# A change to a kernel

A Trainium2 kernel in raw Bass. Each change is traced through the code before it is run; then its result is given, and at the end why.

## The kernel

This version passes the check below. Parts that the changes do not touch are left out, as marked.

~~~python
from collections import namedtuple
from contextlib import ExitStack, contextmanager
import numpy as np
import concourse.bass as bass
from concourse import mybir
F32 = mybir.dt.float32
F32R = mybir.dt.float32r
BF16 = mybir.dt.bfloat16
I32 = mybir.dt.int32
U8 = mybir.dt.uint8
ALU = mybir.AluOpType
ACT = mybir.ActivationFunctionType
AX_X = mybir.AxisListType.X
P = 128
B, S, D = 8, 112, 512
KC = D // P
T = B * S
NH = 2
HB = B // NH
# ... lines 20 to 26 left out
E_MOE, TOPK, EI = 32, 8, 256
NC = EI // P
NP_ = 3
HP = P // 2
# ... lines 31 to 33 left out
NHC = 2 * NBC
NR = 4
# ... lines 36 to 41 stand in the diff
FFN = 2048
NG = 4
GQ = 8
PW = EW // NP_
# ... lines 46 to 66 left out
NROW = _at
NROW0 = 6 * D
@contextmanager
def semaphores(nc, name):
    taken = []
    def sem(n):
        taken.append(nc.alloc_semaphore(f"{name}_{n}"))
        return taken[-1]
    yield sem
    nc.clear_and_free_semaphores(taken)
    nc.all_engine_barrier()
class Early:
    def __init__(self, srcs, raws, his, los, reuses=False, arrived=None):
        self.srcs, self.raws, self.his, self.los, self.reuses = srcs, raws, his, los, reuses
        self.arrived = arrived
    def add(self, src, raw, hi, lo):
        for pieces, piece in ((self.srcs, src), (self.raws, raw), (self.his, hi), (self.los, lo)):
            pieces.append(piece)
    def load(self, sp, loaded):
        for src, raw in zip(self.srcs, self.raws):
            sp.dma_start(raw, src).then_inc(loaded, 16)
    def split_high(self, act, loaded, hi_done):
# ... lines 89 to 114 stand in the diff
                sp.dma_start(dst, src).then_inc(arrived, 16)
# ... lines 116 to 123 stand in the diff
                    dve.wait_ge(self.first.x_in[b // 2], 16)
                dve.bn_stats(g.stats[:, b, :], src[:, b, :]).then_inc(self.stats_done, 1)
        for b in range(B):
            if self.first:
                dve.wait_ge(self.stats_done, b + 1)
            dve.bn_aggr(mv[:, b, :], g.stats[:, b, :]).then_inc(self.aggr_done, 1)
# ... lines 130 to 164 stand in the diff
        def transposed_high(b):
            act.wait_ge(self.tr_done, b + 1)
            act.activation(g.hT_hi[:, :, b * S:(b + 1) * S], g.bank[b][:, 0:KC * S].rearrange("p (k s) -> p k s", k=KC),
                           ACT.Copy).then_inc(self.hi_done, 1)
        for b in range(2):
            transposed_high(b)
# ... lines 171 to 181 stand in the diff
                                 g.const("ident")[0:S, 0:S])
            t.then_inc(self.tr_done, 1)
def mm3(pe, out, w_hi, w_lo, x_hi, x_lo, first, last):
# ... lines 185 to 187 left out
def project(nc, g, norm, name, w_dram, M, out, weights, bias=None, scale=None, rope=None, value=None, also=None,
            early=None, meanwhile=None, parts=None, spill=None, needs=None):
    with ExitStack() as ctx:
        def sb(n, shape, dt=F32):
            return ctx.enter_context(nc.sbuf_tensor(f"{name}_{n}", shape, dt))
        sem = ctx.enter_context(semaphores(nc, name))
        raw, w_hi, w_lo = weights
        if also:
            also_dram, also_raw, also_all_hi, also_all_lo, also_arrived = also
            AW = also_all_hi.shape[1] // (M // 2)
            also_in, also_hi, also_lo, also_seen = map(sem, ("also_in", "also_hi", "also_lo", "also_seen"))
        if early:
# ... lines 200 to 205 stand in the diff
            cosd = sb("cosd", [P, 4, HT])
            swap_done, sin_done, cos_done = map(sem, ("swap", "sin", "cos"))
        if value:
            v_dram, v_out, heads, hd, v_bias = value
            v_raw = sb("v_raw", [P, KC, D])
            v_hi = sb("v_hi", [P, KC, D], F32R)
# ... lines 212 to 217 stand in the diff
            if M > 4:
# ... lines 219 to 332 left out
        def _(dve):
# ... lines 334 to 369 left out
            if value:
                for b in range(B if heads is not None else 0):
# ... lines 372 to 376 left out
                    elif hd == 16:
# ... lines 378 to 380 left out
                        dve.tensor_copy(dst[:, :, 48:64], src[:, :, 1, :]).then_inc(v_done, 1)
                    elif v_bias is not None:
                        dve.tensor_tensor(v_out[0:S, b, :], src, v_bias, ALU.add).then_inc(v_done, 1)
                    else:
                        dve.tensor_copy(v_out[0:S, b, :], src).then_inc(v_done, 1)
        @block.tensor
        def _(pe):
            def unit(i, u, t):
                r = 2 * u + t
                for k in range(KC):
                    x = mm3(pe, g.bank[r][:, 0:HT], w_hi[:, u, k * P:(k + 1) * P], w_lo[:, u, k * P:(k + 1) * P],
# ... lines 392 to 403 stand in the diff
                    for t in range(NH):
                        pe.wait_ge(out_done, 4 * i + 2 * u + t + 1)
                        unit(i, u, t)
            if value:
                pe.wait_ge(v_lo_done, 1)
                for b in range(B):
                    if b >= 4:
                        pe.wait_ge(v_done, b - 3)
                    for k in range(KC):
                        x = mm3(pe, g.bank[4 + b % 4][0:S, :], g.hT_hi[:, k, b * S:(b + 1) * S],
# ... lines 414 to 420 stand in the diff
    NK = S + 1 if sink is not None else S
    with ExitStack() as ctx:
        def sb(n, shape, dt=F32):
            return ctx.enter_context(nc.sbuf_tensor(f"{name}_{n}", shape, dt))
        sem = ctx.enter_context(semaphores(nc, name))
# ... lines 426 to 428 left out
        top = sb("top", [S, 2, 4, 4])
# ... lines 430 to 438 left out
        ps_s, ps_t, ps_o, ps_y = g.bank[0:4], g.bank[4:6], g.bank[6], g.bank[7]
        (wo_in, q_done, s_done, sr_done, top_done, sub_done, exp_done, t_done, pT_done, pv_done, few_done, rT_mm,
         r_done, oT_done, y_done, add_done, bo_done, sink_set) = map(sem, (
# ... lines 442 to 447 stand in the diff
        def rounds(n):
            if SG == 1:
# ... lines 450 to 456 left out
        def _(pool):
            def subtract(n, j):
# ... lines 459 to 461 left out
                pool.tensor_tensor(p_rows[:, n % 2, j], s_rows[:, n % 2, j],
                                   top[:, n % 2, j, :].unsqueeze(2).broadcast_to([S, 4, NK]), ALU.subtract
                                   ).then_inc(sub_done, 1)
# ... lines 465 to 476 stand in the diff
                if b >= 2:
                    act.wait_ge(s_done, SG * (b - 1))
                for i in range(2):
                    act.activation(q_half[:, b % 2, i], qT[:, :, b * S:(b + 1) * S], ACT.Copy,
                                   scale=halves[:, i:i + 1]).then_inc(q_done, 1)
# ... lines 482 to 512 left out
        def _(dve):
# ... lines 514 to 527 left out
            def heads_out(b):
                dve.wait_ge(pv_done, SG * (b + 1))
                dve.wait_ge(r_done, b + 1)
                if b:
                    dve.wait_ge(y_done, b)
                dve.tensor_tensor(oT[:, :, :], ps_o[:, 0:KC * S].rearrange("p (c s) -> p c s", c=KC), r_T[:, :, :],
                                  ALU.mult).then_inc(oT_done, 1)
            def add(b):
                dve.wait_ge(y_done, b + 1)
                if wo_bias is not None:
                    dve.wait_ge(bo_done, b + 1)
# ... lines 539 to 545 stand in the diff
                dve.wait_ge(sink_set, 1)
# ... lines 547 to 549 left out
            for n in range(N):
# ... lines 551 to 554 left out
                for j in range(4):
                    if n + 2 < N:
                        scale_bias_max(n + 2, j)
# ... lines 558 to 563 stand in the diff
        def _(pe):
            def scores(n):
                b = n // SG
# ... lines 567 to 618 left out
            for n in range(N):
# ... lines 620 to 624 left out
                if n + 1 < N:
                    for j in range(4):
                        turn(n + 1, j)
# ... lines 628 to 634 stand in the diff
    with ExitStack() as ctx:
        def sb(n, shape, dt=F32):
            return ctx.enter_context(nc.sbuf_tensor(f"{name}_{n}", shape, dt))
        sem = ctx.enter_context(semaphores(nc, name))
# ... lines 639 to 641 left out
        kT = sb("kT", [P, 2, KC, S2P])
# ... lines 643 to 650 left out
        if clip:
# ... lines 652 to 654 left out
            stats = sb("stats", [S, 6])
            mv = sb("mv", [S, 2])
            var = sb("var", [S, 1])
            rstd = sb("rstd", [S, 1])
            scaled = sb("scaled", [S, D])
            clip_done, beta_done, st_done, mv_done, var_done, rstd_done, sc_done = map(
                sem, ("clip", "beta", "st", "mv", "var", "rstd", "sc"))
        else:
# ... lines 663 to 667 left out
            one_row = sb("one_row", [P, S], BF16)
# ... lines 669 to 674 stand in the diff
        @block.sync
# ... lines 676 to 682 left out
        def _(pool):
# ... lines 684 to 689 left out
                pool.tensor_tensor(rstd[:, :], var[:, :], g.const("power")[0:S, 0:1], ALU.pow).then_inc(rstd_done, 1)
# ... lines 691 to 702 left out
            for b in range(B):
                if clip:
# ... lines 705 to 709 left out
                    if b + 2 < B:
# ... lines 711 to 721 stand in the diff
                pool.tensor_copy(r_wide[:, :, :], r_den[:, :].unsqueeze(2).broadcast_to([S, H, HD])
# ... lines 723 to 749 left out
        def _(dve):
# ... lines 751 to 812 left out
            def add(b):
                dve.wait_ge(rows_done, b + 1)
                if clip:
# ... lines 816 to 819 left out
                    dve.tensor_scalar(var[:, :], mv[:, 1:2], 1e-5, None, ALU.add).then_inc(var_done, 1)
                    dve.scalar_tensor_tensor(scaled[:, :], y_rows[:, :], mv[:, 0:1], norm.gamma,
                                             ALU.subtract, ALU.mult).then_inc(sc_done, 1)
                else:
                    dve.tensor_tensor(x[:, b, :], x[:, b, :], y_rows[:, :], ALU.add).then_inc(add_done, 1)
            def finish(b):
                if clip:
                    dve.wait_ge(sc_done, b + 1)
                    dve.wait_ge(rstd_done, b + 1)
                    dve.wait_ge(beta_done, b + 1)
# ... lines 830 to 836 stand in the diff
                for j in range(4):
# ... lines 838 to 840 left out
                if b:
                    rows_of(b - 1)
# ... lines 843 to 848 stand in the diff
                for j in range(8, 12):
# ... lines 850 to 856 left out
            def max_batch(b):
# ... lines 858 to 869 left out
                for h in range(4, 8):
                    top(b, h)
                if b:
# ... lines 873 to 878 stand in the diff
                turned(b, 6)
# ... lines 880 to 894 left out
                    max_batch(b)
# ... lines 896 to 901 stand in the diff
        @block.tensor
        def _(pe):
            def project_part(b, at, to):
# ... lines 905 to 1046 left out
def group_attention(nc, g, name, x2, q, kT, v_parts, weights, wq_dram, wo_dram, rope, causal, refill):
    N = NG * B
# ... lines 1049 to 1052 left out
    scale = float(P) ** -0.5
    with ExitStack() as ctx:
        def sb(n, shape, dt=F32):
            return ctx.enter_context(nc.sbuf_tensor(f"{name}_{n}", shape, dt))
        sem = ctx.enter_context(semaphores(nc, name))
# ... lines 1058 to 1065 left out
        top = sb("top", [S, 2, 4])
# ... lines 1067 to 1367 left out
def moe(nc, g, name, x, x_back, x2, w, wr_dram, bias, consts_dram, w_dram, rows_dram, sums_dram):
    with ExitStack() as ctx:
        def sb(n, shape, dt=F32):
            return ctx.enter_context(nc.sbuf_tensor(f"{name}_{n}", shape, dt))
        sem = ctx.enter_context(semaphores(nc, name))
# ... lines 1373 to 1391 left out
        mv = sb("mv", [S, B, 2])
        ms = sb("ms", [S, B])
        rrms = sb("rrms", [S, B])
# ... lines 1395 to 1397 left out
        before = sb("before", [S, S], BF16)
# ... lines 1399 to 1403 left out
        first = sb("first", [S, E_MOE])
        place = sb("place", [S, B, TOPK])
        blk = sb("blk", [S, B, TOPK])
        row = sb("row", [S, B, TOPK])
# ... lines 1408 to 1429 left out
        rows = [sb(f"slot_rows{i}", [P, HR]) for i in range(NR - 1)]
# ... lines 1431 to 1448 left out
        halves = (slice(0, HP), slice(HP, P))
# ... lines 1450 to 1458 left out
        (zero_set, c16_done, aggr_done, sq_done, ms_done, rrms_done, y_done, tr_done, hT_done, x_done) = map(sem, (
            "zero", "c16", "aggr", "sq", "ms", "rrms", "y", "tr", "hT", "x"))
# ... lines 1461 to 1534 left out
            pool.tensor_tensor(rrms[:, :], ms[:, :], g.const("power")[0:S, :], ALU.pow).then_inc(rrms_done, 1)
# ... lines 1536 to 1693 left out
                dve.tensor_scalar(over[:, :], mconst("halves")[0:E_MOE], nb[:, 0:1], None, ALU.is_lt).then_inc(nb_step, 1)
# ... lines 1695 to 1762 left out
            dve.tensor_copy(before[:, :], mconst("before")[0:S]).then_inc(c16_done, 1)
# ... lines 1764 to 2011 left out
def experts(nc, g, norm, name, w_dram, E, acc, weights, shares_dram=None):
    U = NH * NC
    DT = NH * KC
    with ExitStack() as ctx:
        def sb(n, shape, dt=F32):
            return ctx.enter_context(nc.sbuf_tensor(f"{name}_{n}", shape, dt))
        sem = ctx.enter_context(semaphores(nc, name))
# ... lines 2019 to 2023 left out
        share = sb("share", [P, 2, T]) if shares_dram is not None else None
        ps_g, ps_u, ps_d = g.bank[0:2], g.bank[2:4], g.bank[4:8]
        (raw_in, hi_done, lo_done, gu_done, silu_done, prod_done, sh_done, ah_done, al_done, d_done, acc_done,
# ... lines 2027 to 2032 stand in the diff
            n = (E - 2) // 2
# ... lines 2034 to 2100 left out
        def _(dve):
# ... lines 2102 to 2107 left out
            def unit(e, n):
                t, c = divmod(n, NC)
                dve.wait_ge(silu_done, U * e + n + 1)
                dve.tensor_tensor(prod[:, c, :], ps_u[c][:, 0:HT], silu[:, c, :], ALU.mult).then_inc(prod_done, 1)
                dve.wait_ge(ah_done, U * e + n + 1)
                dve.tensor_tensor(a_lo[:, t, c, :], prod[:, c, :], a_hi[:, t, c, :].bitcast(F32),
                                  ALU.subtract).then_inc(al_done, 1)
            def body(e, slot, first, last):
                unit(e, 0)
                if not first:
                    add(e - 1, 1)
                unit(e, 1)
                unit(e, 2)
                add(e, 0)
                unit(e, 3)
            norm.vector(dve)
            dve.sem_inc(prod_done, PR0)
            dve.sem_inc(acc_done, AC0)
            dve.memset(acc[:, :, :], 0.0).then_inc(zero, 1)
            dve.wait_ge(zero, 1)
            each_expert(dve, body)
            add(E - 1, 1)
        @block.tensor
        def _(pe):
# ... lines 2132 to 2141 left out
            def down(e, slot, t):
                pe.wait_ge(al_done, U * e + NC * (t + 1))
                for f in range(KC):
                    n = DT * e + KC * t + f
                    pe.wait_ge(acc_done, n + 1)
                    for c in range(NC):
                        at = slice(2 * KC * EI + c * D + f * P, 2 * KC * EI + c * D + (f + 1) * P)
                        y = mm3(pe, ps_d[f][:, 0:HT], w_hi[:, slot, at], w_lo[:, slot, at], a_hi[:, t, c, :],
                                a_lo[:, t, c, :], c == 0, c == NC - 1)
# ... lines 2151 to 2160 stand in the diff
                if first:
                    pe.wait_ge(norm.lo_done, B)
# ... lines 2163 to 2169 stand in the diff
def add_back(nc, g, name, x, acc, out=None):
    with semaphores(nc, name) as sem, nc.Block() as block:
# ... lines 2172 to 2197 left out
def transposed(nc, g, name):
    with nc.sbuf_tensor(f"{name}_hT_hi", [P, KC, T], F32R) as hi, nc.sbuf_tensor(f"{name}_hT_lo", [P, KC, T], F32R) as lo:
        g.hT_hi, g.hT_lo = hi, lo
        yield
# ... lines 2202 to 2207 left out
def program(nc, a, out):
    with ExitStack() as ctx:
        def sb(n, shape, dt=F32):
            return ctx.enter_context(nc.sbuf_tensor(n, shape, dt))
        g = Shared()
        g.bank = [ctx.enter_context(nc.psum_tensor(f"bank{i}", [P, 512], F32)) for i in range(8)]
        consts = sb("consts", [P, NCONST])
        rows = sb("late_rows", [P, NROW - NROW0])
        pvec = sb("pvec", [P, 16])
        x_at = (nc.sbuf_base + 31) // 32 * 32
        x = sb("x", [S, B, D])
        g.const = lambda n: consts[:, CONSTS[n][0]:CONSTS[n][0] + CONSTS[n][1]]
        def row(n):
            at, width = ROWS[n]
            return rows0[:, at:at + width] if at < NROW0 else rows[:, at - NROW0:at - NROW0 + width]
        g.row = row
        x_mask = sb("x_mask", [CW, B * CK], I32)
        x_high = sb("x_high", [CW, B * CK])
        y_mask = sb("y_mask", [CW, B * CK], U8)
# ... lines 2227 to 2232 stand in the diff
        loaded = nc.alloc_semaphore("loaded")
        ready = nc.alloc_semaphore("ready")
        x_spilled = nc.dram_tensor("x_spilled", (S, B, D), F32).ap()
# ... lines 2236 to 2241 stand in the diff
        pvec_in, consts_in = nc.alloc_semaphore("pvec_in"), nc.alloc_semaphore("consts_in")
        pair_in = [nc.alloc_semaphore(f"x_in{i}") for i in range(B // 2)]
        first = First(loads=[(x[:, 2 * i:2 * i + 2, :], a["x"][2 * i:2 * i + 2].rearrange("b s d -> s b d"), pair_in[i])
                             for i in range(B // 2)] + [(consts[:, :], a["consts"], consts_in)],
                      x_in=pair_in, consts_in=consts_in)
        small_loads = [(pvec[:, :], a["pvec"], pvec_in), (x_mask[:, :], a["x_mask"], loaded), (y_mask[:, :], a["y_mask"], loaded),
                       (rows0[:, :], a["rows"][0:NROW0].partition_broadcast(P), loaded),
                       (rows[:, :], a["rows"][NROW0:NROW].partition_broadcast(P), loaded)]
        def small_parts(dve):
            dve.memset(g.ones[:, :], 1.0).then_inc(ready, 1)
# ... lines 2252 to 2258 left out
        def weight_pair(st, name):
            return tuple(st.enter_context(nc.sbuf_tensor(f"{name}_{n}", [P, 2, KC * P], dt))
                         for n, dt in (("raw", F32), ("w_hi", F32R), ("w_lo", F32R)))
        def first_pair(w_dram, weights, reuses=False):
            return Early([w_dram[u] for u in range(2)], *([w[:, u, :] for u in range(2)] for w in weights), reuses)
# ... lines 2264 to 2266 left out
        def expert_weights(st, name):
            return (st.enter_context(nc.sbuf_tensor(f"{name}_raw", [P, EW], F32)),
                    st.enter_context(nc.sbuf_tensor(f"{name}_w_hi", [P, 2, EW], F32R)),
                    st.enter_context(nc.sbuf_tensor(f"{name}_w_lo", [P, 2, EW], F32R)))
        def first_expert(w_dram, weights):
            raw, w_hi, w_lo = weights
            pieces = [slice(i * PW, (i + 1) * PW) for i in range(NP_)]
            return Early([w_dram[0, :, at] for at in pieces], [raw[:, at] for at in pieces],
                         [w_hi[:, 0, at] for at in pieces], [w_lo[:, 0, at] for at in pieces])
        with ExitStack() as st:
            qk = st.enter_context(nc.sbuf_tensor("a_qk", [P, 2 * KC, T], F32))
# ... lines 2278 to 2290 stand in the diff
            kv_lo = st.enter_context(nc.sbuf_tensor("x_kv_lo", [P, 2, KC, D], F32R))
            context = context_parts(st, "x")
# ... lines 2293 to 2330 stand in the diff
            qk = st.enter_context(nc.sbuf_tensor("b_qk", [P, 2 * KC, T], F32))
            v = st.enter_context(nc.sbuf_tensor("b_v", [S, B, 2 * D], F32))
            bias = st.enter_context(nc.sbuf_tensor("b_bias", [S, 32, S], F32))
            with transposed(nc, g, "b"), ExitStack() as w:
                weights = weight_pair(w, "b")
                y_mask_row = w.enter_context(nc.sbuf_tensor("y_mask_row", [P, B * S2], U8))
# ... lines 2337 to 2375 stand in the diff
    return np.ascontiguousarray(w.reshape(k, P, m, P).transpose(2, 1, 0, 3).reshape(m, P, k * P))
def by_partition(w):
    return np.ascontiguousarray(w.reshape(-1, P, w.shape[1]).transpose(1, 0, 2))
# ... lines 2379 to 2400 left out
        at = np.arange(P) % half
# ... lines 2402 to 2409 left out
        to = np.arange(P)
# ... lines 2411 to 2418 left out
    at = np.arange(P)
# ... lines 2420 to 2423 left out
    put_m("halves", np.tile(np.arange(T // HP)[None, :] * HP, (P, 1)).astype(np.float32))
# ... lines 2425 to 2459 left out
    for n, src in (("x_wq", "L0_xattn_Wq"), ("y_wq", "L1_xattn_wq")):
# ... lines 2461 to 2463 left out
    for n, src in (("x_wo", "L0_xattn_Wo"), ("y_wo", "L1_xattn_wo"), ("y_wg", "L1_xattn_wg")):
        o[n] = by_partition(i[src].T)
    for n, src in (("x_mask", "mask_BxS2_ik0"), ("y_mask", "mask_BxS2_bk0")):
# ... lines 2467 to 2480 left out
~~~

## The check

Each version is built for the chip and then run in the instruction-level simulator with its race detector on. The run must end, and the outputs must be finite and agree with the reference within bounds. A version can fail by a data race, a semaphore race, a deadlock, NaN or inf, wrong values, a read of memory that it has not written, or a refusal by the build. The simulator fills memory that was never written with NaN and refuses most reads of bytes that still belong to an earlier tile.

## Change 1, to the kernel above

~~~diff
--- before.py
+++ after.py
@@ -36,6 +36,9 @@
 TAIL = 10
 RING = 5
 FRONT = 5
+SBUF_TOP = 229344
+ROWS_AT = SBUF_TOP - 4 * B * D
+GATE_AT = ROWS_AT - 4 * B * D
 TROWS = (T // P + 1) * P
 HR = D + E_MOE
 EW = 2 * KC * EI + NC * D
@@ -89,26 +92,61 @@
         act.wait_ge(loaded, 16 * len(self.raws))
         for raw, hi in zip(self.raws, self.his):
             act.activation(hi, raw, ACT.Copy).then_inc(hi_done, 1)
+    def split_one_low(self, dve, n, hi_done, lo_done):
+        dve.wait_ge(hi_done, n + 1)
+        dve.tensor_tensor(self.los[n], self.raws[n], self.his[n].bitcast(F32), ALU.subtract).then_inc(lo_done, 1)
     def split_low(self, pool, hi_done, lo_done):
         for n, (raw, hi, lo) in enumerate(zip(self.raws, self.his, self.los)):
             pool.wait_ge(hi_done, n + 1)
             pool.tensor_tensor(lo, raw, hi.bitcast(F32), ALU.subtract).then_inc(lo_done, 1)
 class Norm:
-    def __init__(self, ctx, nc, g, name, src, kind, eps2=0.0, w=None, keep=None, early=None, ahead=(), first=None):
-        def sb(n, shape):
-            return ctx.enter_context(nc.sbuf_tensor(f"{name}_{n}", shape, F32))
-        sem = ctx.enter_context(semaphores(nc, name))
-        self.g, self.src, self.kind, self.eps2, self.w, self.early, self.ahead, self.first = (
-            g, src, kind, eps2, w, early, ahead, first)
-        self.h = keep if keep is not None else sb("h", [S, B, D])
-        self.y = self.h if kind == "ln" else sb("y", [S, B, D])
-        self.mv, self.var, self.rstd, self.ssq, self.ms, self.rrms = (
-            sb(n, s) for n, s in (("mv", [S, B, 2]), ("var", [S, B]), ("rstd", [S, B]), ("ssq", [S, B]), ("ms", [S, B]),
-                                  ("rrms", [S, B])))
+    def __init__(self, nc, g, name, src, kind, eps2=0.0, w=None, keep=None, rows=None, ready=0):
+        self.stack = ExitStack()
+        sem = self.stack.enter_context(semaphores(nc, name))
+        self.g, self.src, self.kind, self.eps2, self.w, self.ready = g, src, kind, eps2, w, ready
+        self.front = ready or HB
+        self.y = rows
+        self.h = keep if kind == "ln_rms" else rows
+        self.mv, self.var, self.rstd, self.ssq, self.ms, self.rrms = g.norm
+        self.ahead, self.first = (), None
         (self.stats_done, self.aggr_done, self.var_done, self.rstd_done, self.h_done, self.ssq_done, self.ms_done,
          self.rrms_done, self.y_done, self.tr_done, self.hi_done, self.lo_done, self.early_in, self.early_hi,
          self.early_lo) = map(sem, ("stats", "aggr", "var", "rstd", "h", "ssq", "ms", "rrms", "y", "tr", "hi", "lo",
                                     "early_in", "early_hi", "early_lo"))
+    def begin(self, ctx, early, ahead=(), first=None):
+        ctx.enter_context(self.stack)
+        self.early, self.ahead, self.first = early, ahead, first
+        return self
+    def row_stats(self, dve, b):
+        dve.bn_stats(self.g.stats[:, b, :], self.src[:, b, :]).then_inc(self.stats_done, 1)
+    def moments(self, dve, b):
+        dve.wait_ge(self.stats_done, b + 1)
+        dve.bn_aggr(self.mv[:, b, :], self.g.stats[:, b, :]).then_inc(self.aggr_done, 1)
+        dve.wait_ge(self.aggr_done, b + 1)
+        dve.tensor_scalar(self.var[:, b:b + 1], self.mv[:, b, 1:2], 1e-5, None, ALU.add).then_inc(self.var_done, 1)
+    def roots(self, pool, b):
+        power, one = self.g.const("power")[0:S, 0:1], slice(b, b + 1)
+        rstd, ssq, ms, rrms = (t[:, one] for t in (self.rstd, self.ssq, self.ms, self.rrms))
+        pool.wait_ge(self.var_done, b + 1)
+        pool.tensor_tensor(rstd, self.var[:, one], power, ALU.pow).then_inc(self.rstd_done, 1)
+        if self.kind == "ln_rms":
+            pool.wait_ge(self.rstd_done, b + 1)
+            pool.tensor_tensor(ssq, rstd, rstd, ALU.mult).then_inc(self.ssq_done, 1)
+            pool.wait_ge(self.ssq_done, 2 * b + 1)
+            pool.tensor_tensor(ssq, ssq, self.mv[:, b, 1:2], ALU.mult).then_inc(self.ssq_done, 1)
+            pool.wait_ge(self.ssq_done, 2 * b + 2)
+            pool.tensor_scalar(ms, ssq, self.eps2, None, ALU.add).then_inc(self.ms_done, 1)
+            pool.wait_ge(self.ms_done, b + 1)
+            pool.tensor_tensor(rrms, ms, power, ALU.pow).then_inc(self.rrms_done, 1)
+    def rows(self, dve, b):
+        dve.wait_ge(self.rstd_done, b + 1)
+        dve.tensor_scalar(self.h[:, b, :], self.src[:, b, :], self.mv[:, b, 0:1], self.rstd[:, b:b + 1],
+                          ALU.subtract, ALU.mult).then_inc(self.h_done, 1)
+        if self.kind == "ln_rms":
+            dve.wait_ge(self.rrms_done, b + 1)
+            dve.wait_ge(self.h_done, b + 1)
+            dve.scalar_tensor_tensor(self.y[:, b, :], self.h[:, b, :], self.rrms[:, b:b + 1], self.w,
+                                     ALU.mult, ALU.mult).then_inc(self.y_done, 1)
     def sync(self, sp):
         if self.first:
             for dst, src, arrived in self.first.loads:
@@ -116,8 +154,27 @@
         self.early.load(sp, self.early_in)
         for dst, src, arrived in self.ahead:
             sp.dma_start(dst, src).then_inc(arrived, 16)
+    def low(self, dve, b):
+        g = self.g
+        dve.wait_ge(self.hi_done, b + 1)
+        dve.tensor_tensor(g.hT_lo[:, :, b * S:(b + 1) * S], g.bank[b][:, 0:KC * S].rearrange("p (k s) -> p k s", k=KC),
+                          g.hT_hi[:, :, b * S:(b + 1) * S].bitcast(F32), ALU.subtract).then_inc(self.lo_done, 1)
     def vector(self, dve):
-        g, src, mv, rstd, h, y = self.g, self.src, self.mv, self.rstd, self.h, self.y
+        g, src, mv, rstd, h = self.g, self.src, self.mv, self.rstd, self.h
+        if self.ready:
+            for b in range(self.ready, B):
+                self.moments(dve, b)
+            pieces = len(self.early.raws)
+            for b in range(HB):
+                self.low(dve, b)
+                if b < pieces:
+                    self.early.split_one_low(dve, b, self.early_hi, self.early_lo)
+            for b in range(HB, self.ready):
+                self.low(dve, b)
+            for b in range(self.ready, B):
+                self.rows(dve, b)
+                self.low(dve, b)
+            return
         for b in range(B):
             if self.first:
                 if b % 2 == 0:
@@ -130,35 +187,20 @@
         dve.wait_ge(self.aggr_done, B)
         dve.tensor_scalar(self.var[:, :], mv[:, :, 1], 1e-5, None, ALU.add).then_inc(self.var_done, 1)
         dve.wait_ge(self.rstd_done, 1)
-        if self.kind == "ln_rms":
-            dve.tensor_tensor(self.ssq[:, :], rstd[:, :], rstd[:, :], ALU.mult).then_inc(self.ssq_done, 1)
-            dve.wait_ge(self.ssq_done, 1)
-            dve.tensor_tensor(self.ssq[:, :], self.ssq[:, :], mv[:, :, 1], ALU.mult).then_inc(self.ssq_done, 1)
-            dve.wait_ge(self.ssq_done, 2)
-            dve.tensor_scalar(self.ms[:, :], self.ssq[:, :], self.eps2, None, ALU.add).then_inc(self.ms_done, 1)
         for b in range(B):
             dve.tensor_scalar(h[:, b, :], src[:, b, :], mv[:, b, 0:1], rstd[:, b:b + 1],
                               ALU.subtract, ALU.mult).then_inc(self.h_done, 1)
-        if self.kind == "ln_rms":
-            dve.wait_ge(self.rrms_done, 1)
-            for b in range(B):
-                dve.wait_ge(self.h_done, b + 1)
-                dve.scalar_tensor_tensor(y[:, b, :], h[:, b, :], self.rrms[:, b:b + 1], self.w,
-                                         ALU.mult, ALU.mult).then_inc(self.y_done, 1)
         for b in range(B):
-            dve.wait_ge(self.hi_done, b + 1)
-            dve.tensor_tensor(g.hT_lo[:, :, b * S:(b + 1) * S],
-                              g.bank[b][:, 0:KC * S].rearrange("p (k s) -> p k s", k=KC),
-                              g.hT_hi[:, :, b * S:(b + 1) * S].bitcast(F32), ALU.subtract).then_inc(self.lo_done, 1)
+            self.low(dve, b)
     def gpsimd(self, pool):
-        power = self.g.const("power")[0:S, :]
+        if self.ready:
+            for b in range(self.ready, B):
+                self.roots(pool, b)
+            return
         if self.first:
             pool.wait_ge(self.first.consts_in, 16)
         pool.wait_ge(self.var_done, 1)
-        pool.tensor_tensor(self.rstd[:, :], self.var[:, :], power, ALU.pow).then_inc(self.rstd_done, 1)
-        if self.kind == "ln_rms":
-            pool.wait_ge(self.ms_done, 1)
-            pool.tensor_tensor(self.rrms[:, :], self.ms[:, :], power, ALU.pow).then_inc(self.rrms_done, 1)
+        pool.tensor_tensor(self.rstd[:, :], self.var[:, :], self.g.const("power")[0:S, :], ALU.pow).then_inc(self.rstd_done, 1)
         self.early.split_low(pool, self.early_hi, self.early_lo)
     def scalar(self, act):
         g = self.g
@@ -171,11 +213,11 @@
         self.early.split_high(act, self.early_in, self.early_hi)
         for b in range(2, B):
             transposed_high(b)
-    def tensor(self, pe):
+    def transposes(self, pe, at, to):
         g, ready = self.g, self.h_done if self.kind == "ln" else self.y_done
-        if self.first:
+        if self.first and at == 0:
             pe.wait_ge(self.first.consts_in, 16)
-        for b in range(B):
+        for b in range(at, to):
             pe.wait_ge(ready, b + 1)
             for k in range(KC):
                 t = pe.transpose(g.bank[b][:, k * S:(k + 1) * S], self.y[:, b, k * P:(k + 1) * P],
@@ -200,6 +242,7 @@
             early_in, early_hi, early_lo = map(sem, ("early_in", "early_hi", "early_lo"))
         raw_in = [sem("raw_in0"), sem("raw_in1")]
         hi_done, lo_done, mm_done, out_done = map(sem, ("hi", "lo", "mm", "out"))
+        top = {"y_proj": GATE_AT, "b_proj": SBUF_TOP}.get(name, ROWS_AT)
         if rope:
             near = rope[2]
             turned = sb("turned", [P, 4, HT])
@@ -212,6 +255,7 @@
             v_lo = sb("v_lo", [P, KC, D], F32R)
             v_in, v_set, v_hi_done, v_lo_done, v_mm, v_done, part_done = map(
                 sem, ("v_in", "v_set", "v_hi", "v_lo", "v_mm", "v_done", "part"))
+        assert nc.sbuf_base <= top, (name, nc.sbuf_base, top)
         block = ctx.enter_context(nc.Block())
         def each_pair(e, body):
             body(0, False)
@@ -392,12 +436,14 @@
                             g.hT_hi[:, k, t * HT:(t + 1) * HT], g.hT_lo[:, k, t * HT:(t + 1) * HT],
                             k == 0, k == KC - 1)
                 x.then_inc(mm_done, 1)
-            norm.tensor(pe)
+            norm.transposes(pe, 0, norm.front)
             for t in range(NH):
                 pe.wait_ge(norm.lo_done, HB * (t + 1))
                 for u in range(2):
                     pe.wait_ge(norm.early_lo, u + 1)
                     unit(0, u, t)
+                    if t == 0 and u == 0:
+                        norm.transposes(pe, norm.front, B)
             with pe.Fori(1, M // 2) as i:
                 for u in range(2):
                     pe.wait_ge(lo_done, 2 * i + u + 1)
@@ -414,7 +460,7 @@
                                 g.hT_lo[:, k, b * S:(b + 1) * S], v_hi[:, k, :], v_lo[:, k, :], k == 0, k == KC - 1)
                     x.then_inc(v_mm, 1)
 def self_attention(nc, g, name, x, qT, kT, v, heads, scale, bias, wo_dram, tables_dram, wo_bias=None, sink=None, bias_in=None,
-                   halves=None):
+                   halves=None, following=None):
     SG = heads // 16
     N = B * SG
     HD = 32
@@ -442,6 +488,7 @@
              "wo_in", "q", "s", "sr", "top", "sub", "exp", "t", "pT", "pv", "few", "rT", "r", "oT", "y", "add", "bo",
              "sink_set"))
         tables_in = sem("tables_in")
+        assert nc.sbuf_base <= (GATE_AT if sink is not None else ROWS_AT)
         block = ctx.enter_context(nc.Block())
         def head_rows(j):
             return slice(HD * j, HD * (j + 1))
@@ -465,12 +512,16 @@
             if sink is not None:
                 pool.tensor_copy(s_rows[:, :, :, :, S], sink.rearrange("p (g j h) -> p g j h", g=2, j=4)).then_inc(sink_set, 1)
             for n in range(N):
+                if n >= SG + 2 and (n - 2) % SG == 0:
+                    following.roots(pool, (n - 2) // SG - 1)
                 for j in range(4):
                     if sink is not None and n == 0 and j == 0:
                         pool.wait_ge(sink_set, 1)
                     subtract(n, j)
                 if wo_bias is not None:
                     pool.tensor_tensor(x[:, n, :], x[:, n, :], wo_bias, ALU.add).then_inc(bo_done, 1)
+            for b in range((N - 3) // SG, B - 1):
+                following.roots(pool, b)
         @block.scalar
         def _(act):
             def take_q(b):
@@ -539,7 +590,9 @@
                 dve.tensor_tensor(x[:, b, :], ps_y[0:S, :], x[:, b, :], ALU.add).then_inc(add_done, 1)
             def row_stats(b):
                 dve.wait_ge(add_done, b + 1)
-                dve.bn_stats(g.stats[:, b, :], x[:, b, :])
+                following.row_stats(dve, b)
+                if b < following.ready:
+                    following.moments(dve, b)
             if bias_in:
                 dve.wait_ge(bias_in, 16)
             if sink is not None:
@@ -558,6 +611,8 @@
                     if ends and j == 0:
                         heads_out(b)
                 if ends:
+                    if b:
+                        following.rows(dve, b - 1)
                     add(b)
                     row_stats(b)
         @block.tensor
@@ -628,7 +683,7 @@
                 if n % SG == SG - 1:
                     out_rows(n // SG)
 def cross_attention(nc, g, name, x, qT, ctx_dram, context, w_hi, w_lo, wo_dram, kind, k_bias=None, v_bias=None,
-                    mask_cols=None, mask_row=None, gate=None, norm=None):
+                    mask_cols=None, mask_row=None, gate=None, norm=None, following=None):
     H, HD = 16, 32
     UN = KC + CK
     clip = kind == "clip"
@@ -669,6 +724,7 @@
             one_set, top_done, t_done, pT_done, rd_done, wide_done, rT_mm = map(
                 sem, ("one", "top", "t", "pT", "rd", "wide", "rT_mm"))
         ps_s, ps_kv, ps_o, ps_y = g.bank[0:4], g.bank[4:6], g.bank[6], g.bank[7]
+        assert nc.sbuf_base <= (ROWS_AT if clip else GATE_AT)
         block = ctx.enter_context(nc.Block())
         def by_head(ap):
             return ap.rearrange("p (c s) -> p c s", s=S)
@@ -711,11 +767,15 @@
                         split_low(b + 2)
                     chunk_sum(b, 3)
                     pool.tensor_tensor(x[:, b, :], x[:, b, :], norm.beta, ALU.add).then_inc(beta_done, 1)
+                    if b:
+                        following.roots(pool, b - 1)
                     if b == B - 1:
                         root(b)
                     continue
                 if b + 2 < B:
                     split_low(b + 2)
+                if b:
+                    following.roots(pool, b - 1)
                 pool.wait_ge(rd_done, b + 1)
                 if b:
                     pool.wait_ge(rT_mm, b)
@@ -830,7 +890,9 @@
                     dve.scalar_tensor_tensor(x[:, b, :], scaled[:, :], rstd[:, 0:1], x[:, b, :], ALU.mult, ALU.add
                                              ).then_inc(add_done, 1)
                 dve.wait_ge(add_done, b + 1)
-                dve.bn_stats(g.stats[:, b, :], x[:, b, :])
+                following.row_stats(dve, b)
+                if b < following.ready:
+                    following.moments(dve, b)
             def clip_batch(b):
                 if b:
                     heads_out(b - 1)
@@ -843,6 +905,8 @@
                     add(b - 1)
                 for j in range(4, 8):
                     clip_scores(b, j)
+                if b >= 2:
+                    following.rows(dve, b - 2)
                 if b:
                     finish(b - 1)
                 keys_values(b + 1, 2)
@@ -873,6 +937,8 @@
                     rows_of(b - 1)
                 turned(b, 4)
                 turned(b, 5)
+                if b >= 2:
+                    following.rows(dve, b - 2)
                 if b:
                     add(b - 1)
                     finish(b - 1)
@@ -896,6 +962,7 @@
             if not clip:
                 inverse(B - 1)
             heads_out(B - 1)
+            following.rows(dve, B - 2)
             rows_of(B - 1)
             add(B - 1)
             finish(B - 1)
@@ -2027,6 +2094,7 @@
          zero) = map(sem, ("raw_in", "hi", "lo", "gu", "silu", "prod", "sh", "ah", "al", "d", "acc", "zero"))
         share_in = [sem("share_in0"), sem("share_in1")]
         block = ctx.enter_context(nc.Block())
+        assert nc.sbuf_base <= ROWS_AT
         PR0, AC0, D0, SH0 = NC, KC, DT, 2 * U
         def each_expert(eng, body):
             body(0, 0, True, False)
@@ -2151,10 +2219,13 @@
                     y.then_inc(d_done, 1)
             def body(e, slot, first, last):
                 if first:
-                    pe.wait_ge(norm.early_lo, NP_)
+                    pe.wait_ge(norm.early_lo, 2)
                     pe.wait_ge(norm.lo_done, HB)
                 pe.wait_ge(lo_done, NP_ * (e + 1))
                 gate_up(e, slot, 0)
+                if first:
+                    norm.transposes(pe, norm.front, B)
+                    pe.wait_ge(norm.early_lo, NP_)
                 if not first:
                     down(e - 1, 1 - slot, 1)
                 gate_up(e, slot, 1)
@@ -2163,7 +2234,7 @@
                 gate_up(e, slot, 2)
                 down(e, slot, 0)
                 gate_up(e, slot, 3)
-            norm.tensor(pe)
+            norm.transposes(pe, 0, norm.front)
             pe.sem_inc(d_done, D0)
             each_expert(pe, body)
             down(E - 1, (E - 1) % 2, 1)
@@ -2227,6 +2298,9 @@
         y_valid = sb("y_valid", [CW, B * CK])
         g.ones = sb("ones", [P, 32])
         g.stats = sb("stats", [S, B, 6])
+        g.norm = [sb(f"norm_{n}", shape) for n, shape in (("mv", [S, B, 2]), ("var", [S, B]), ("rstd", [S, B]),
+                                                          ("ssq", [S, B]), ("ms", [S, B]), ("rrms", [S, B]))]
+        norm_rows = nc.alloc_sbuf_tensor_at("norm_rows", [S, B, D], F32, offset=ROWS_AT)
         rs = sb("rs", [P, 1])
         m_rows = nc.dram_tensor("m_rows", (TROWS, HR), F32).ap()
         m_sums = [nc.dram_tensor(f"m_sum{i}", (TROWS, D), F32).ap() for i in range(4)]
@@ -2236,6 +2310,8 @@
         x_out, x_back = nc.alloc_semaphore("x_out"), nc.alloc_semaphore("x_back")
         x_kv_in, x_ctx_in, y_kv_in, y_ctx_in, b_bias_in, y_mask_in = (
             nc.alloc_semaphore(n) for n in ("x_kv_in", "x_ctx_in", "y_kv_in", "y_ctx_in", "b_bias_in", "y_mask_in"))
+        to_mixture = ctx.enter_context(ExitStack())
+        x2 = to_mixture.enter_context(nc.sbuf_tensor("f_x2", [S, B, D], F32))
         first_two = ctx.enter_context(ExitStack())
         rows0 = first_two.enter_context(nc.sbuf_tensor("early_rows", [P, NROW0], F32))
         bo_rs = first_two.enter_context(nc.sbuf_tensor("bo_rs", [P, D], F32))
@@ -2278,13 +2354,14 @@
             v = st.enter_context(nc.sbuf_tensor("a_v", [S, B, D], F32))
             with transposed(nc, g, "a"), ExitStack() as w:
                 weights = weight_pair(w, "a")
-                norm = Norm(w, nc, g, "a_norm", x, "ln", first=first, early=first_pair(a["a_wqk"], weights),
-                            ahead=small_loads)
+                norm = Norm(nc, g, "a_norm", x, "ln", rows=norm_rows).begin(w, first_pair(a["a_wqk"], weights), small_loads, first)
                 project(nc, g, norm, "a_proj", a["a_wqk"], 2 * KC, qk, weights, bias=pvec[:, 0:8],
                         value=(a["a_wv"], v, 16, 32, g.row("a_bv")[0:S]), meanwhile=small_parts, needs=pvec_in)
             causal = g.const("causal")[0:S].unsqueeze(1).broadcast_to([S, 4, S])
+            assert nc.sbuf_base <= ROWS_AT
+            x_norm = Norm(nc, g, "x_norm", x, "ln", rows=norm_rows, ready=B - 1)
             self_attention(nc, g, "a_att", x, qk[:, 0:KC], qk[:, KC:2 * KC], v, 16, 32 ** -0.5, lambda sg, j: causal,
-                           a["a_wo"], a["spread4"], wo_bias=g.row("a_bo")[0:S])
+                           a["a_wo"], a["spread4"], wo_bias=g.row("a_bo")[0:S], following=x_norm)
         with ExitStack() as st:
             q = st.enter_context(nc.sbuf_tensor("x_q", [P, KC, T], F32))
             kv_hi = st.enter_context(nc.sbuf_tensor("x_kv_hi", [P, 2, KC, D], F32R))
@@ -2293,38 +2370,37 @@
             with transposed(nc, g, "x"), ExitStack() as w:
                 weights = weight_pair(w, "x")
                 kv_raw = w.enter_context(nc.sbuf_tensor("x_kv_raw", [P, 2 * KC * D], F32))
-                norm = Norm(w, nc, g, "x_norm", x, "ln", early=first_pair(a["x_wq"], weights),
-                          ahead=[(kv_raw[:, :], a["x_wkv"], x_kv_in),
-                                 (context[0][:, :, :], a["ctxT"][0], x_ctx_in)])
-                project(nc, g, norm, "x_proj", a["x_wq"], KC, q, weights, bias=pvec[:, 8:12], scale=32 ** -0.5,
+                x_norm.begin(w, first_pair(a["x_wq"], weights), [(kv_raw[:, :], a["x_wkv"], x_kv_in),
+                                                                 (context[0][:, :, :], a["ctxT"][0], x_ctx_in)])
+                project(nc, g, x_norm, "x_proj", a["x_wq"], KC, q, weights, bias=pvec[:, 8:12], scale=32 ** -0.5,
                         also=(a["x_wkv"], kv_raw, flat(kv_hi), flat(kv_lo), x_kv_in),
                         early=Early([a["ctxT"][0]], *([c[:, :, :]] for c in context), arrived=x_ctx_in))
+            f_norm = Norm(nc, g, "f_norm", x, "ln_rms", eps2=1e-5, w=g.row("ln1_w")[0:S], keep=x2, rows=norm_rows, ready=B - 1)
             cross_attention(nc, g, "x_att", x, q, a["ctxT"], context, kv_hi, kv_lo, a["x_wo"], "clip", k_bias=pvec[:, 12:16],
                             v_bias=g.row("x_bv")[0:CW], mask_cols=x_high,
                             norm=OutputNorm(rs=rs[0:S, 0:1], bo_rs=bo_rs[0:S, :], gamma=g.row("gamma")[0:S],
-                                            beta=g.row("beta")[0:S]))
+                                            beta=g.row("beta")[0:S]), following=f_norm)
         first_two.close()
-        with nc.sbuf_tensor("f_x2", [S, B, D], F32) as x2:
-            with ExitStack() as st:
-                v_lo = st.enter_context(nc.sbuf_tensor("f_v_lo", [S, B, D], F32R))
-                v_hi = nc.alloc_sbuf_tensor_at("f_v_hi", [S, B, D], F32R, offset=x_at)
-                v_parts = (lambda b: v_hi[:, b, :]), (lambda b: v_lo[:, b, :])
-                kT = st.enter_context(nc.sbuf_tensor("f_kT", [P, NG, T], F32))
-                weights = weight_pair(st, "f")
-                causal = g.const("causal")[0:S].unsqueeze(1).broadcast_to([S, 4, S])
-                rope = (g.const("cos128"), g.const("sin128"), 0)
-                with transposed(nc, g, "f"):
-                    with ExitStack() as w:
-                        norm = Norm(w, nc, g, "f_norm", x, "ln_rms", eps2=1e-5, w=g.row("ln1_w")[0:S], keep=x2,
-                                  early=first_pair(a["f_wk"], weights))
-                        project(nc, g, norm, "f_k", a["f_wk"], NG, kT, weights, rope=rope, value=(a["f_wv"], None, NG, P, None),
-                                early=first_pair(a["f_wq"][0], weights, reuses=True), parts=v_parts,
-                                spill=(x[:, :, :], x_spilled, x_out))
-                    with nc.sbuf_tensor("f_q", [P, GQ, T], F32) as q:
-                        group_attention(nc, g, "f_att", x2, q, kT, v_parts, weights, a["f_wq"], a["f_wo"], rope,
-                                        causal, refill=(x[:, :, :], x_spilled, x_back))
-            moe(nc, g, "m", x, x_back, x2, g.row("ln2_w")[0:S], a["m_wr"], g.row("expert_bias")[0:S], a["m_consts"],
-                a["m_w"], m_rows, m_sums)
+        with ExitStack() as st:
+            v_lo = st.enter_context(nc.sbuf_tensor("f_v_lo", [S, B, D], F32R))
+            v_hi = nc.alloc_sbuf_tensor_at("f_v_hi", [S, B, D], F32R, offset=x_at)
+            v_parts = (lambda b: v_hi[:, b, :]), (lambda b: v_lo[:, b, :])
+            kT = st.enter_context(nc.sbuf_tensor("f_kT", [P, NG, T], F32))
+            weights = weight_pair(st, "f")
+            causal = g.const("causal")[0:S].unsqueeze(1).broadcast_to([S, 4, S])
+            rope = (g.const("cos128"), g.const("sin128"), 0)
+            with transposed(nc, g, "f"):
+                with ExitStack() as w:
+                    f_norm.begin(w, first_pair(a["f_wk"], weights))
+                    project(nc, g, f_norm, "f_k", a["f_wk"], NG, kT, weights, rope=rope, value=(a["f_wv"], None, NG, P, None),
+                            early=first_pair(a["f_wq"][0], weights, reuses=True), parts=v_parts,
+                            spill=(x[:, :, :], x_spilled, x_out))
+                with nc.sbuf_tensor("f_q", [P, GQ, T], F32) as q:
+                    group_attention(nc, g, "f_att", x2, q, kT, v_parts, weights, a["f_wq"], a["f_wo"], rope,
+                                    causal, refill=(x[:, :, :], x_spilled, x_back))
+        moe(nc, g, "m", x, x_back, x2, g.row("ln2_w")[0:S], a["m_wr"], g.row("expert_bias")[0:S], a["m_consts"],
+            a["m_w"], m_rows, m_sums)
+        to_mixture.close()
         y_bias = ctx.enter_context(nc.sbuf_tensor("y_bias", [P, B * S2], BF16))
         norm_w = ctx.enter_context(nc.sbuf_tensor("norm_w", [P, D], F32))
         with ExitStack() as st:
@@ -2337,39 +2413,41 @@
                 def mask_to_bias(dve):
                     dve.wait_ge(y_mask_in, 32)
                     dve.tensor_scalar(y_bias[:, :], y_mask_row[:, :], 1.0, -NEG, ALU.subtract, ALU.mult)
-                norm = Norm(w, nc, g, "b_norm", x, "ln", early=first_pair(a["b_wqk"], weights),
+                h = w.enter_context(nc.sbuf_tensor("b_norm_h", [S, B, D], F32))
+                norm = Norm(nc, g, "b_norm", x, "ln", rows=h).begin(
+                    w, first_pair(a["b_wqk"], weights),
                           ahead=[(bias[:, :, :], a["b_bias"], b_bias_in),
                                  (y_mask_row[:, :], a["y_mask_row"].partition_broadcast(P), y_mask_in),
                                  (norm_w[:, :], a["norm_w"].partition_broadcast(P), y_mask_in)])
                 project(nc, g, norm, "b_proj", a["b_wqk"], 2 * KC, qk, weights, rope=(g.const("cos16"), g.const("sin16"), 8),
                         value=(a["b_wv"], v, 32, 16, None), meanwhile=mask_to_bias)
+            gate = nc.alloc_sbuf_tensor_at("y_gate", [S, B, D], F32, offset=GATE_AT)
+            y_norm = Norm(nc, g, "y_norm", x, "ln_rms", eps2=1e-6, w=norm_w[0:S], keep=gate, rows=norm_rows, ready=B - 1)
             self_attention(nc, g, "b_att", x, qk[:, 0:KC], qk[:, KC:2 * KC], v, 32, 16 ** -0.5,
                            lambda sg, j: bias[:, 16 * sg + 4 * j:16 * sg + 4 * j + 4, :], a["b_wo"],
-                           a["spread8"], sink=g.row("offset")[0:S], bias_in=b_bias_in, halves=g.const("halves"))
+                           a["spread8"], sink=g.row("offset")[0:S], bias_in=b_bias_in, halves=g.const("halves"), following=y_norm)
         with ExitStack() as st:
             q = st.enter_context(nc.sbuf_tensor("y_q", [P, KC, T], F32))
-            gate = st.enter_context(nc.sbuf_tensor("y_gate", [S, B, D], F32))
             kv_hi = st.enter_context(nc.sbuf_tensor("y_kv_hi", [P, 2, KC, D], F32R))
             kv_lo = st.enter_context(nc.sbuf_tensor("y_kv_lo", [P, 2, KC, D], F32R))
             context = context_parts(st, "y")
             with transposed(nc, g, "y"), ExitStack() as w:
                 weights = weight_pair(w, "y")
                 kv_raw = w.enter_context(nc.sbuf_tensor("y_kv_raw", [P, 2 * KC * D], F32))
-                norm = Norm(w, nc, g, "y_norm", x, "ln_rms", eps2=1e-6, w=norm_w[0:S], keep=gate,
-                          early=first_pair(a["y_wq"], weights),
-                          ahead=[(kv_raw[:, :], a["y_wkv"], y_kv_in),
-                                 (context[0][:, :, :], a["ctxT"][0], y_ctx_in)])
-                project(nc, g, norm, "y_proj", a["y_wq"], KC, q, weights, scale=32 ** -0.5,
+                y_norm.begin(w, first_pair(a["y_wq"], weights), [(kv_raw[:, :], a["y_wkv"], y_kv_in),
+                                                                 (context[0][:, :, :], a["ctxT"][0], y_ctx_in)])
+                project(nc, g, y_norm, "y_proj", a["y_wq"], KC, q, weights, scale=32 ** -0.5,
                         value=(a["y_wg"], gate, None, None, None), also=(a["y_wkv"], kv_raw, flat(kv_hi), flat(kv_lo), y_kv_in),
                         early=Early([a["ctxT"][0]], *([c[:, :, :]] for c in context), arrived=y_ctx_in))
+            z_norm = Norm(nc, g, "z_norm", x, "ln", rows=norm_rows, ready=B - 1)
             cross_attention(nc, g, "y_att", x, q, a["ctxT"], context, kv_hi, kv_lo, a["y_wo"], "max", mask_cols=y_valid,
-                            mask_row=y_bias, gate=gate)
+                            mask_row=y_bias, gate=gate, following=z_norm)
         with ExitStack() as st:
             acc = st.enter_context(nc.sbuf_tensor("z_acc", [P, KC, T], F32))
             with transposed(nc, g, "z"), ExitStack() as w:
                 weights = expert_weights(w, "z")
-                norm = Norm(w, nc, g, "z_norm", x, "ln", early=first_expert(a["z_w"], weights))
-                experts(nc, g, norm, "z_exp", a["z_w"], FFN // EI, acc, weights)
+                z_norm.begin(w, first_expert(a["z_w"], weights))
+                experts(nc, g, z_norm, "z_exp", a["z_w"], FFN // EI, acc, weights)
             add_back(nc, g, "z_add", x, acc, out)
 def chunked(w):
     k, m = w.shape[0] // P, w.shape[1] // P
~~~

### Trace

1. The diff in order.
 - Constants `SBUF_TOP`, `ROWS_AT` = 212960, `GATE_AT` = 196576.
 - `Early.split_one_low` on the Vector queue.
 - `Norm` split into `row_stats`, `moments`, `roots`, `rows`, `low`, with counts per batch and shared `g.norm`.
 - `vector`/`gpsimd` gain a `ready` path; `tensor` becomes `transposes(at, to)`.
 - `project`: front transposes, unit (0,0), then the other transposes.
 - `self_attention` and `cross_attention`: `following.roots`, `following.rows`, moments; several asserts on `sbuf_base`.
 - `experts`: `early_lo` wait of 2, transposes of batch 7 moved behind `gate_up(e, slot, 0)`.
 - `program`: `norm_rows`, `x2` and `y_gate` placed and built earlier.

2. Are all roots issued in `self_attention`? SG=1, N=8: n=3 gives roots 0, n=7 gives 4, the tail `range(5, 7)` gives 5 and 6. SG=2, N=16: n=4, 6, ..., 14 give 0..5, the tail `range(6, 7)` gives 6. `rows(b-1)` runs for b=1..7, so rows 0..6 exist at block end. Seven batches match `ready=B-1`=7.

3. Can roots and rows wait on each other there? SG=1: pool reaches `roots(0)` at n=3, after subtract 0..2. It waits `var_done` 1, which Vector issues at the end of batch 0. Vector at batch 1 waits `rstd_done` 1, which needs only that root. In the middle, rows(3) at batch 4 needs roots(3), at pool n=6 behind subtract(5); the scores of 5 were prepared by `scale_bias_max(n + 2, j)` at n=3. The last, rows(6), uses the tail root. SG=2 has a wider margin. The printed lines show no cycle, though the subtract waits are left out.

4. Cross attention, clip: pool iteration b ends with `roots(b - 1)`, after the beta that `finish(b-1)` wants. `rows(b - 2)` in batch b uses pool iteration b-1. At b=7 roots(6) precedes `root(7)`, and Vector's `rows(6)` precedes `finish(7)`, so the order agrees. Max: roots(b-1) waits for `finish(b-1)` inside `max_batch(b)`, while pool's own `r_wide` of b is wanted by heads_out(b), later. `rows(6)` after `heads_out(7)` finds roots(6) already ahead of r_wide(7). Closed on the printed lines.

5. Operands and ordering of `roots`: `ssq` is squared, waited at 2b+1, multiplied, waited at 2b+2. All operands are SBUF, as GpSimd requires under the Trainium skill's "PSUM — Partial Sum Buffer". `mv[b]` is written by `bn_aggr`, waited through `aggr_done`, then through `var_done`. `rows` waits `rstd_done`, `rrms_done` and `h_done` before its second instruction. No unordered access here.

6. Who writes the new buffers? `norm_rows[0:7]` comes from `rows` in the attention block, `[7]` from `vector`. `y_gate` serves as `h` and is later overwritten by the value projection. `norm_w` arrives before b_att, because `mask_to_bias` waits `y_mask_in` at 32. The space totals cannot be formed, since constants and context sizes are left out.

7. `project`, ready path. Vector: moments(7), low 0, piece 0, low 1, piece 1, low 2..6, rows(7), low(7). PE: transposes 0..6, wait `lo_done` 4, `early_lo` 1, unit(0,0,0) into bank 0, transposes(7) into bank 7, and so on. Unit (0,0,0) reads columns 0..447, batches 0..3, and bank 0 was read by low(0). The printed body of `unit` has no wait on a seed; `out_done` is waited only inside the Fori. Vector at low(7) needs tr 8, which PE issues after the unit without needing anything later from Vector. No deadlock. With `ready=0`, front is 4 and `lo_done` 4 is reachable from transposes 0..3.

8. `experts`: are two pieces enough? EW = 2·4·256 + 2·512 = 3072, PW = 1024. Gate and up fill 0..2047, pieces 0 and 1; the down weights start at `2 * KC * EI` = 2048, piece 2. The `early_lo` wait of 3 stands before any down. Data for gate_up 0 is complete: lo_done 4 covers batches 0..3, and its banks 0 and 2 lie apart from bank 7.

9. Does `gate_up(0, slot, 0)` wait on anything that Vector gives only after the norm? Vector runs `norm.vector(dve)`, then `dve.sem_inc(prod_done, PR0)` with PR0 = NC = 2, then `sem_inc(acc_done, AC0)`. These lines are untouched. A seed of NC fits exactly one use: gate/up outputs rotate over NC=2 banks each (`ps_g`, `ps_u`), and unit n may write bank c only after the product of unit n-2 has read it. With the seed, that wait reads U·e + n + 1 on `prod_done`. The printed sibling has the same form: `down` waits `pe.wait_ge(acc_done, n + 1)` with the seed AC0 = KC = 4 for four `ps_d` banks. The body of `gate_up` is left out, so its wait is inferred from the seed.

10. The first trip with that wait. PE: transposes(0, 7) make tr_done 7. PE passes `early_lo` 2 and `lo_done` 4, then in gate_up(0, slot, 0) waits `prod_done` ≥ 1, value 0.
 Vector: low 0..6 with pieces 0..2 pass, rows(7) passes once pool's roots(7) is done, and h_done becomes 8. Then `low(7)` waits `hi_done` 8.
 Scalar: `transposed_high(7)` waits `tr_done` 8.
 The eighth transpose is `norm.transposes(pe, norm.front, B)`, behind gate_up on the PE queue. So PE waits for the seed, the seed stands behind low(7), low(7) needs Scalar, and Scalar needs PE.

11. Could anything else raise `prod_done`? The only other printed increment is in `unit`, later on the same Vector queue. Before the change, all eight transposes preceded gate_up, so `norm.vector` could finish and release the seed. That order has been turned round. `project` escaped this in step 7 because its first units carry no seeded wait.

12. Left over: the raw reload waits on the Sync queue are left out, so the effect of moving the early split from pool to Vector there cannot be settled. No race shows in the printed lines. The cycle in step 10 holds on every schedule if gate_up's wait has the form that its seed implies. The forecast is a hang in the last block, z_exp, with PE, Vector and Scalar waiting on each other.

Verdict before the run: it deadlocks (chance of passing: 12 in 100).

### Result

The version deadlocked.

~~~text
DeadlockException: Deadlock detected!
simulate(): machine quiescent with 45 timeline(s) still parked — deadlock:
  core 0 I-33977: parked on SemWait { wait: SyncWait { sync_type: semaphore, id: 132, ant_name: Some("z_exp_hi"), wait_mode: sem_ge_imm, wait_value: Some(4), wait_reg: None }, receive_overhead_ns: 35 }
  core 0 I-34044: parked on SemWait { wait: SyncWait { sync_type: semaphore, id: 125, ant_name: Some("z_norm_tr"), wait_mode: sem_ge_imm, wait_value: Some(8), wait_reg: None }, receive_overhead_ns: 8 }
  core 0 I-34209: parked on SemWait { wait: SyncWait { sync_type: semaphore, id: 126, ant_name: Some("z_norm_hi"), wait_mode: sem_ge_imm, wait_value: Some(8), wait_reg: None }, receive_overhead_ns: 7 }
  core 0 I-34455: parked on SemWait { wait: SyncWait { sync_type: semaphore, id: 136, ant_name: Some("z_exp_prod"), wait_mode: sem_ge_imm, wait_value: Some(1), wait_reg: None }, receive_overhead_ns: 29 }
[cut]
~~~

## Trying a fix

Step 10 found it: PE parks on `z_exp_prod` 1, Scalar on `z_norm_tr` 8, Vector on `z_norm_hi` 8. The wait on `z_exp_hi` 4 likely follows. `prod_done` needs its seed before `norm.vector(dve)`; moving that line keeps the later transposes.

~~~diff
--- before.py
+++ after.py
@@ -2189,6 +2189,6 @@
                 add(e, 0)
                 unit(e, 3)
+            dve.sem_inc(prod_done, PR0)
             norm.vector(dve)
-            dve.sem_inc(prod_done, PR0)
             dve.sem_inc(acc_done, AC0)
             dve.memset(acc[:, :, :], 0.0).then_inc(zero, 1)
~~~

With the seed of 2 on Vector's queue first, both units of the first half can start, and PE reaches the eighth transpose. Their banks 0 to 3 are free, because PE has waited for `norm.lo_done` 4. The `acc_done` seed may stay, since no `down` precedes that transpose. The risk is a raw reload that overtakes the low split now on Vector; its waits are left out. The hang may have hidden such a race. Chance of passing: 79 in 100.

The patched version passed the check.

The run confirms that the seed's place was the fault: with that line moved, z_exp ends with right values, though the patched version was not run on a chip. The patch cures the hang, adds no wait and gives up no part of the change. The raw reload feared in the forecast rests on left-out waits; the check reports no race there.

## Why change 1 failed

The rule that decides the case comes from the code and the message: it must be possible to satisfy a wait without any work queued behind it. Before the change, all eight transposes stood ahead of the first `gate_up`, so the norm could finish and Vector could reach the seed. A chip would hang on the same cycle, since each engine runs its own stream and synchronises only by semaphores, as the Trainium skill says in "Trainium Architecture — The Big Picture"; it was not run there.

The trace in hindsight. The forecast before change 1 was right. Step 10 decided it, with step 9 supplying the seed behind `norm.vector(dve)`; both hold. Step 9 inferred the `prod_done` wait of `gate_up` from the seed, as its body is left out, and the message bears that out. Step 12 left the reload waits open; the patched version passes with them unchanged, so the check finds no fault there. Steps 3 and 4 rested partly on left-out waits; that pass bears out their finding of no cycle in attention.

To carry over. When a change moves a producer behind other work on its queue, list each wait in that work and check that its increment, an initial `sem_inc` seed included, neither needs the moved producer nor is queued, on any engine, behind something that needs it, directly or through other waits.
